# A change to a kernel

A Trainium2 kernel in Tile. Each change is traced through the code before it is run; then its result is given, and at the end why.

## The inputs

From the reference program:

~~~python
kernel_name = 'mk_gps_d2_gnn_r16_37ac4c'
~~~

The reference program's inputs, by name, type and shape:

~~~text
x: float32 [3125, 256]
src: int32 [103125]
dst: int32 [103125]
edge_type_8: int32 [103125]
L0_gnn_theta_w: float32 [256, 256]
L0_gnn_theta_b: float32 [256]
L0_gnn_phi_w: float32 [256, 256]
L0_gnn_phi_b: float32 [256]
L0_mix_W_qkv: float32 [256, 768]
L0_mix_b_qkv: float32 [768]
L0_mix_W_out: float32 [256, 256]
L0_mix_b_out: float32 [256]
L0_ffn_Wr: float32 [256, 8]
L0_ffn_br: float32 [8]
L0_ffn_W1: float32 [8, 256, 512]
L0_ffn_b1: float32 [8, 512]
L0_ffn_W2: float32 [8, 512, 256]
L0_ffn_b2: float32 [8, 256]
L0_ffn_gamma: float32 [256]
L0_ffn_beta: float32 [256]
L1_gnn_basis: float32 [4, 256, 256]
L1_gnn_comp: float32 [8, 4]
L1_gnn_loop_w: float32 [256, 256]
L1_gnn_h_bias: float32 [256]
L1_gnn_ln_gamma: float32 [256]
L1_gnn_ln_beta: float32 [256]
L1_mix_W_qkv: float32 [256, 384]
L1_mix_W_out: float32 [128, 256]
L1_mix_b_out: float32 [256]
L1_ffn_gamma: float32 [256]
L1_ffn_beta: float32 [256]
L1_ffn_Wr: float32 [256, 8]
L1_ffn_br: float32 [8]
L1_ffn_W1: float32 [8, 256, 512]
L1_ffn_b1: float32 [8, 512]
L1_ffn_W2: float32 [8, 512, 256]
L1_ffn_b2: float32 [8, 256]
~~~

## The kernel

This version passes the check below. Parts that the changes do not touch are left out, as marked.

~~~python
import math
from collections import deque
from contextlib import ExitStack
import concourse.bass as bass
import concourse.tile as tile
from concourse import mybir
from concourse.bass import ds
from concourse.masks import make_identity
from concourse._compat import with_exitstack
F32 = mybir.dt.float32
BF16 = mybir.dt.bfloat16
I32 = mybir.dt.int32
AF = mybir.ActivationFunctionType
ALU = mybir.AluOpType
AX = mybir.AxisListType
PSUM = bass.MemoryType.PSUM
DRAM = bass.MemoryType.DRAM
P = 128
D = 256
NN = 3125
NT = 25
NPAD = NT * P
LAST = NN - (NT - 1) * P
TE = 806
EPAD = TE * P
# ... lines 26 to 29 left out
NX = 8
# ... lines 31 to 39 left out
QUADS = tuple(slice(4 * q, 4 * q + 4) for q in range(6)) + (slice(24, 25),)
STRETCH = 416
CUTS = (1, 2, 4, 7, 10, 13, 16, 19, 22, 24, 25)
GROUPS = tuple(range(a, b) for a, b in zip(CUTS, CUTS[1:])) + (range(0, 1),)
# ... lines 44 to 49 stand in the diff
def rows(t):
    return LAST if t == NT - 1 else P
def chunks(n, most):
    k = -(-n // most)
    at = [n * i // k for i in range(k + 1)]
    return list(zip(at, at[1:]))
@with_exitstack
def gps_kernel(ctx: ExitStack, tc: tile.TileContext, a, out):
    nc = tc.nc
    V, S, G, PE = nc.vector, nc.scalar, nc.gpsimd, nc.tensor
    dram = ctx.enter_context(tc.tile_pool(name="dram", bufs=1, space=DRAM))
    keep = ctx.enter_context(tc.tile_pool(name="keep", bufs=1))
    small = ctx.enter_context(tc.tile_pool(name="small", bufs=6))
    work = ctx.enter_context(tc.tile_pool(name="work", bufs=2))
    ps_mm = ctx.enter_context(tc.tile_pool(name="ps_mm", bufs=4, space=PSUM))
    ps_tr = ctx.enter_context(tc.tile_pool(name="ps_tr", bufs=2, space=PSUM))
    ps_acc = ctx.enter_context(tc.tile_pool(name="ps_acc", bufs=1, space=PSUM))
# ... lines 67 to 70 left out
    xT = keep.tile([P, 2, NPAD], F32, name="xT")
# ... lines 72 to 84 left out
    ones_row = ones[0:1, :]
# ... lines 86 to 95 left out
    before = keep.tile([P, NX, NX], F32, name="before")
    G.iota(before, pattern=[[1, NX], [-1, NX]], base=0, channel_multiplier=0, allow_small_or_imprecise_dtypes=True)
    V.tensor_scalar(before, before, 0.0, None, op0=ALU.is_gt)
    def row_load(name, ap, n, pool):
        t = pool.tile([1, n], F32, name=name)
        S.dma_start(t, ap.rearrange("(o n) -> o n", o=1))
        return t
    def bcast_load(name, ap, n, pool):
        t = pool.tile([P, n], F32, name=name)
        S.dma_start(t, bass.AP(tensor=ap.tensor, offset=ap.offset, ap=[[0, P], [1, n]]))
        return t
    def mat_load(name, ap, pool, n, eng=None):
        k = ap.shape[0] // P
        t = pool.tile([P, k, n], F32, name=name)
        (eng or S).dma_start(t, ap.rearrange("(c p) n -> p c n", p=P))
        return t
    def stats(src, mv):
        st = small.tile([P, 6], F32, name="bnst")
        V.bn_stats(out=st, in_=src)
        V.bn_aggr(out=mv, in_=st)
# ... lines 116 to 119 left out
    def normalize(dst, src, mv, rs):
        V.tensor_scalar(dst, src, mv[:, 0:1], rs, op0=ALU.subtract, op1=ALU.mult)
    def evac(i, dst, src):
        if i % 2:
            V.tensor_copy(dst, src)
        else:
            S.copy(dst, src)
    def to_xT(t, src):
# ... lines 128 to 130 left out
        S.copy(xT[:, :, t * P : (t + 1) * P], pt)
    def tok_mm(ps, w, t, start=True, stop=True, lhs=None):
        lhs = xT if lhs is None else lhs
        for c in range(2):
            PE.matmul(
                ps, lhs[:, c, t * P : (t + 1) * P], w[:, c, :], start=start and c == 0, stop=stop and c == 1
            )
    def gather(dst, table, idx):
        G.indirect_dma_start(
            out=dst, out_offset=None, in_=table, in_offset=bass.IndirectOffsetOnAxis(ap=idx, axis=0)
        )
    def top2(lg, nt, pool):
# ... lines 143 to 147 left out
        V.tensor_tensor(gt, other, mine, op=ALU.is_gt)
        V.tensor_tensor(eq, other, mine, op=ALU.is_equal)
        V.tensor_tensor(eq, eq, before[:, None, :, :].to_broadcast(sh), op=ALU.mult)
        V.tensor_tensor(gt, gt, eq, op=ALU.add)
        rank = pool.tile([P, nt, NX], F32, name="t2_rank")
        V.reduce_sum(rank, gt, axis=AX.X)
        mx = pool.tile([P, nt, 1], F32, name="t2_mx")
        V.reduce_max(mx, lg, axis=AX.X)
        w = pool.tile([P, nt, NX], F32, name="t2_w")
        V.tensor_tensor(w, lg, mx.to_broadcast([P, nt, NX]), op=ALU.subtract)
        S.activation(w, w, AF.Exp)
        sel = pool.tile([P, nt, NX], F32, name="t2_sel")
        V.tensor_scalar(sel, rank, 1.5, None, op0=ALU.is_lt)
        V.tensor_tensor(w, w, sel, op=ALU.mult)
        sm = pool.tile([P, nt, 1], F32, name="t2_sum")
        V.reduce_sum(sm, w, axis=AX.X)
        V.reciprocal(sm, sm)
        V.tensor_tensor(w, w, sm.to_broadcast([P, nt, NX]), op=ALU.mult)
        return w, rank
    def softmax8(dst, src, pool):
        mx = pool.tile([P, 1], F32, name="s8_mx")
        V.reduce_max(mx, src, axis=AX.X)
        V.tensor_scalar(dst, src, mx, None, op0=ALU.subtract)
        sm = pool.tile([P, 1], F32, name="s8_sm")
        S.activation(dst, dst, AF.Exp, accum_out=sm)
        V.reciprocal(sm, sm)
        V.tensor_scalar(dst, dst, sm, None, op0=ALU.mult)
    def gather_at(dst, table, idx):
        G.indirect_dma_start(
            out=dst, out_offset=None, in_=table, in_offset=bass.IndirectOffsetOnAxis(ap=idx, axis=1)
        )
    def scatter(table, idx, src):
        G.indirect_dma_start(
            out=table, out_offset=bass.IndirectOffsetOnAxis(ap=idx, axis=0), in_=src, in_offset=None
        )
    def general():
# ... lines 184 to 189 left out
        xt_tok = xt.rearrange("p (t d) -> p t d", d=D)
# ... lines 191 to 206 left out
        def starts_of(dst_tile, ep, evp):
# ... lines 208 to 216 left out
            for g in range(NG):
                s = slice(g * GK, (g + 1) * GK)
# ... lines 219 to 251 left out
            V.tensor_tensor(st, run, tot, op=ALU.subtract)
            V.tensor_tensor(st, st, pc[:, :NT], op=ALU.add)
            V.tensor_tensor(st, st, cnt, op=ALU.subtract)
            return cnt, st
        def sort_edges(dst_i):
            sd = dram.tile([EPAD, 1], I32, name="sd")
            ss = dram.tile([EPAD, 1], I32, name="ss")
            sy = dram.tile([EPAD, 1], I32, name="sy")
            nxt = dram.tile([NPAD, 1], F32, name="nxt")
            with tc.tile_pool(name="srt", bufs=1) as sp:
                with tc.tile_pool(name="srt_h", bufs=1) as ep:
# ... lines 263 to 268 left out
                with tc.For_i(0, EPAD, P) as e0:
# ... lines 270 to 280 left out
                    V.reduce_sum(n_all, same, axis=AX.X)
                    V.tensor_tensor(same, same, earlier, op=ALU.mult)
                    n_bef = sp.tile([P, 1], F32, name="n_bef")
                    V.reduce_sum(n_bef, same, axis=AX.X)
# ... lines 285 to 336 left out
        with ExitStack() as l0x:
            l0w = l0x.enter_context(tc.tile_pool(name="l0w", bufs=1))
# ... lines 339 to 342 left out
            w_qkv = mat_load("w_qkv", a["m0_qkv"], l0w, 3 * D)
            b_qkv = row_load("b_qkv", a["m0_bqkv"], 3 * D, l0w)
# ... lines 345 to 349 left out
            with tc.tile_pool(name="e0", bufs=1) as e0p:
# ... lines 351 to 368 left out
                def node_index():
                    with tc.tile_pool(name="nix", bufs=1) as ep:
# ... lines 371 to 394 left out
                def mix_tile(t):
# ... lines 396 to 398 left out
                    pq = ps_mm.tile([P, 512], F32, name="mm")
                    tok_mm(pq, w_qkv[:, :, :512], t, stop=False)
                    PE.matmul(pq, ones_row, b_qkv[:, :512], start=False, stop=True)
                    pvv = ps_mm.tile([P, 512], F32, name="mm")
                    tok_mm(pvv[:, :D], w_qkv[:, :, 512:], t, stop=False)
                    PE.matmul(pvv[:, :D], ones_row, b_qkv[:, 512:], start=False, stop=True)
                    nm = small.tile([P, 2], F32, name="nm")
                    V.reduce_sum(nm, pq.rearrange("p (h d) -> p h d", h=2), axis=AX.X)
                    V.tensor_scalar(nm, nm, -1.0 / D, None, op0=ALU.mult)
                    ss = small.tile([P, 2], F32, name="ss")
                    q2 = m0.tile([P, D], F32, name="q2")
                    k2 = m0.tile([P, D], F32, name="k2")
# ... lines 411 to 414 left out
                    vs = m0.tile([P, D], F32, name="vs")
# ... lines 416 to 472 left out
                with tc.tile_pool(name="m0", bufs=2) as m0, tc.tile_pool(name="gp0", bufs=2) as gp:
                    last = edge_pass(gp, btab[:], src_i, pen, ALU.min, ALU.max, fill)
                    carry_over(last, c_pen, ALU.min, ALU.max, 0)
            fin = l0x.enter_context(tc.tile_pool(name="fin0", bufs=3))
# ... lines 477 to 506 left out
        with ExitStack() as f0x:
# ... lines 508 to 590 left out
            for g in range(7):
# ... lines 592 to 606 left out
                for j, t in enumerate(tiles):
                    py = ps_mm.tile([P, 512], F32, name="mm")
# ... lines 609 to 636 left out
        with ExitStack() as l1x:
            l1w = l1x.enter_context(tc.tile_pool(name="l1w", bufs=1))
# ... lines 639 to 661 left out
            def att_qk(g):
                n = min(512, NPAD - 512 * g)
                for w0, dstT in ((0, qT), (P, kT)):
                    pq = ps_mm.tile([P, 512], F32, name="mm")
# ... lines 666 to 677 left out
            def att_ctx(t):
                r = rows(t)
                pvv = ps_mm.tile([P, 512], F32, name="mm")
                tok_mm(pvv[:, :P], w1qkv[:, :, 2 * P :], t)
                vs = l1w.tile([P, P], F32, name="vs1", bufs=2)
# ... lines 683 to 701 left out
            with tc.tile_pool(name="gp1", bufs=2) as gp:
# ... lines 703 to 706 left out
            fin = l1x.enter_context(tc.tile_pool(name="fin1", bufs=3))
# ... lines 708 to 757 left out
            with tc.tile_pool(name="t2", bufs=1) as t2p:
                w_full, _ = top2(lg1, NT, t2p)
                V.tensor_copy(wf, w_full)
        with tc.tile_pool(name="f1", bufs=2) as f1:
            b2a = f1.tile([NX, D], F32, name="b2a", bufs=1)
            nc.sync.dma_start(b2a, a["f1_b2"])
            for e in range(NX):
# ... lines 765 to 768 left out
                for g in range(7):
# ... lines 770 to 789 left out
                    for j, t in enumerate(tiles):
                        py = ps_mm.tile([P, 512], F32, name="mm")
# ... lines 792 to 811 left out
    with ExitStack() as prx:
# ... lines 813 to 852 left out
        V.tensor_scalar(real, dval, float(NN), None, op0=ALU.is_lt)
# ... lines 854 to 917 left out
        V.tensor_scalar(half, dval, 0.5, None, op0=ALU.add)
        stretches = [None] * 7
        def signs_of(q):
            t = QUADS[q].start
            S.activation(
                signs[:, :TE], firsts[:, :TE], AF.Sign, bias=half[:, t : t + 1], scale=-1.0,
                accum_out=blk_n[:, q : q + 1],
            )
        def counts_of(q):
            t = QUADS[q].start
            V.tensor_scalar(
                junk[:, :TE], firsts[:, :TE], dval[:, t : t + 1], 0.0, op0=ALU.is_le, op1=ALU.add,
                accum_out=blk_n[:, q : q + 1],
# ... lines 931 to 940 left out
        def places_of(q):
            s = QUADS[q]
            for t in range(s.start, s.stop):
                V.tensor_scalar(
                    junk[:, :STRETCH], stretches[q], dval[:, t : t + 1], 0.0, op0=ALU.is_le, op1=ALU.add,
                    accum_out=in_blk[:, t : t + 1],
# ... lines 947 to 962 left out
        V.tensor_tensor(w_b, w_b, th0, op=ALU.subtract)
        idx2 = pre.tile([P, TE], I32, name="idx2")
        V.scalar_tensor_tensor(idx2, src_i, float(NX), typ_i, op0=ALU.mult, op1=ALU.add)
# ... lines 966 to 987 left out
        V.tensor_tensor(dg[:, NT - 1 :], en[:, 28:29], pe_[:, 6:7], op=ALU.subtract)
        V.tensor_tensor(dg, dg, real, op=ALU.mult)
# ... lines 990 to 992 left out
        V.tensor_tensor(key, key, real, op=ALU.mult)
# ... lines 994 to 1002 left out
        for c0 in range(0, NV * NT, 512):
            c1 = min(c0 + 512, NV * NT)
            for lhs, dst in ((ones_b, all_), (not_upto, own)):
                pc = ps_mm.tile([P, 512], F32, name="mm")
                PE.matmul(pc[:, : c1 - c0], lhs, hot_1[:, c0:c1], start=True, stop=True)
                S.copy(dst[:, c0:c1], pc[:, : c1 - c0])
# ... lines 1009 to 1025 left out
        V.tensor_tensor(big, dst_i, nxt_i, op=ALU.is_gt)
        V.reduce_sum(bad[:, 1:2], big, axis=AX.X)
        V.tensor_scalar(bad[:, 1:2], bad[:, 1:2], float(1 << 17), None, op0=ALU.mult)
        V.tensor_tensor(own_e, src_i, dst_i, op=ALU.is_equal)
        V.tensor_tensor(big, nxt_i, dst_i, op=ALU.is_gt)
        V.scalar_tensor_tensor(big, own_e, -1.0, big, op0=ALU.mult, op1=ALU.mult)
        V.reduce_sum(bad[:, 2:3], big, axis=AX.X)
# ... lines 1033 to 1035 left out
        V.tensor_tensor(cum, cum, own, op=ALU.add)
        masks(1)
        V.tensor_tensor(cum, cum, hot_1, op=ALU.mult)
        rank = pre.tile([P, NT], F32, name="rank")
        V.reduce_sum(rank, cum.rearrange("p (v t) -> p t v", t=NT), axis=AX.X)
# ... lines 1041 to 1045 left out
        V.tensor_scalar(r_hi, r_i, 7, None, op0=ALU.logical_shift_right)
# ... lines 1047 to 1062 left out
        V.reduce_sum(steps, fits, axis=AX.X)
        more = pre.tile([P, NT], F32, name="more")
        V.tensor_scalar(more, rank, P / 2 - 0.5, float(SPILL), op0=ALU.is_lt, op1=ALU.mult)
        V.tensor_tensor(steps, steps, more, op=ALU.add)
        V.tensor_tensor(steps, dg, steps, op=ALU.is_gt)
        V.reduce_sum(bad[:, 0:1], steps, axis=AX.X)
# ... lines 1069 to 1071 left out
        for t in range(NT):
            if t == 2:
                V.reduce_sum(bad[:, 0:1], pc[:, :3], axis=AX.X)
# ... lines 1075 to 1083 left out
    def fast():
# ... lines 1085 to 1095 left out
        def edge_pass(gp, table, idx, op, bg, after, groups, most, pace, own, acc_of, aside):
            credit = 0.0
            spill = None
            for g, tiles in enumerate(groups):
                accs = []
                left = sum(STEPS[t] for t in tiles)
                for t in tiles:
                    acc = acc_of(t)
                    for i, (k0, k1) in enumerate(chunks(STEPS[t], most)):
# ... lines 1105 to 1119 left out
                        rate = min(max(sum(c for c, _ in bg) / left, pace[0]), pace[1])
                        left -= k1 - k0
                        credit = min(credit, 0.0) + rate * (k1 - k0) if bg else 0.0
                        aside()
                        while bg and credit > 0.0:
                            cost, job = bg.popleft()
                            job()
                            credit -= cost
                    if t == NT - 1:
# ... lines 1129 to 1131 left out
                        S.copy(spill, pj[: P // 2, :D])
                    accs.append(acc)
# ... lines 1134 to 1137 left out
        xt_tok = xt.rearrange("p (t d) -> p t d", d=D)
# ... lines 1139 to 1142 left out
        f0k = f0h = f0b = None
        w1 = w2 = b1 = b2 = w_rel = basis = gam = bet = w_first = missed = guessed = part = inside = None
        pmean = [None]
        def begin():
            nonlocal f0k, f0h, f0b, w1, w2, b1, b2, w_rel, basis, gam, bet, w_first, missed, guessed, part, inside
            f0k = f0x.enter_context(tc.tile_pool(name="f0k", bufs=1, side="right"))
            f0h = f0x.enter_context(tc.tile_pool(name="f0h", bufs=2, side="right"))
# ... lines 1150 to 1166 left out
        def route(mean, key):
# ... lines 1168 to 1172 left out
            yield
# ... lines 1174 to 1176 left out
            yield from softmax8_(rw, lg, f0k)
# ... lines 1178 to 1183 left out
            yield from softmax8_(rw2[:, 0, :], rw, f0k)
            return top2(rw2, 1, f0k)
        def softmax8_(dst, src, pool):
            mx = pool.tile([P, 1], F32, name="s8_mx")
            V.reduce_max(mx, src, axis=AX.X)
            V.tensor_scalar(dst, src, mx, None, op0=ALU.subtract)
            sm = pool.tile([P, 1], F32, name="s8_sm")
            S.activation(dst, dst, AF.Exp, accum_out=sm)
            yield
            V.reciprocal(sm, sm)
            V.tensor_scalar(dst, dst, sm, None, op0=ALU.mult)
        def load_pair(pick):
# ... lines 1196 to 1199 left out
            V.reduce_sum(ei, tmp8, axis=AX.X)
# ... lines 1201 to 1207 left out
        def guess():
            S.copy(part, pmean[0])
            mean = f0k.tile([P, 2], F32, name="mean_a")
            S.activation(mean, pmean[0], AF.Copy, scale=1.0 / (SEEN * P))
            _, rank = yield from route(mean, "a")
            for i in range(2):
                V.tensor_scalar(guessed[:, i, :], rank[:, 0, :], float(i), None, op0=ALU.is_equal)
            load_pair(guessed)
        def settle():
# ... lines 1217 to 1219 left out
            w_full, rank = settled[:] = yield from route(mean, "b")
            tmp = f0k.tile([P, NX], F32, name="tmp_b")
            hit = f0k.tile([P, 2], F32, name="hit")
            V.tensor_tensor(tmp, guessed[:, 0, :], guessed[:, 1, :], op=ALU.add)
            V.scalar_tensor_tensor(tmp, rank[:, 0, :], 1.5, tmp, op0=ALU.is_lt, op1=ALU.mult)
            V.reduce_sum(hit[:, 0:1], tmp, axis=AX.X)
            V.tensor_scalar(missed, hit[0:1, 0:1], 1.5, None, op0=ALU.is_lt)
# ... lines 1227 to 1233 stand in the diff
                hT = hTs[i] = f0h.tile([P, FC, 3 * P], F32, name=f"hT0_{i}", bufs=1)
                for f in range(FC):
                    ph = ps_mm.tile([P, 512], F32, name="mm")
                    for c in range(2):
                        PE.matmul(
                            ph[:, :n], w1[:, i, c, f * P : (f + 1) * P], xT[:, c, at0 : at0 + n],
                            start=(c == 0), stop=(c == 1),
                        )
                    S.activation(hT[:, f, :n], ph[:, :n], AF.Gelu, bias=b1[:, i, f : f + 1])
        def hidden_products(ts, i):
            at0 = ts[0] * P
            ph = ps_mm.tile([P, 512], F32, name="mm")
            for f in range(FC):
                for c in range(2):
                    PE.matmul(
                        ph[:, f * P : (f + 1) * P], w1[:, i, c, f * P : (f + 1) * P], xT[:, c, at0 : at0 + P],
# ... lines 1250 to 1252 left out
        def hidden_gelus(ts, i, ph):
            hT = hTs[i] = f0h.tile([P, FC, 3 * P], F32, name=f"hT0_{i}", bufs=1)
            for f in range(FC):
                S.activation(hT[:, f, :P], ph[:, f * P : (f + 1) * P], AF.Gelu, bias=b1[:, i, f : f + 1])
        def outputs_a(ts):
            for j, t in enumerate(ts):
                py = pys[t] = pys[t] if t in pys else ps_mm.tile([P, 512], F32, name="mm")
                PE.matmul(py, ones_row, b2.rearrange("o i d -> o (i d)"), start=True, stop=True)
                for i in range(2):
                    for f in range(FC):
                        PE.matmul(
# ... lines 1264 to 1277 stand in the diff
            for b in range(1, 4):
                if b == 2:
                    yield
                V.scalar_tensor_tensor(
                    w, basis[:, b, :, :], comp[:, 4 * r + b : 4 * r + b + 1], w, op0=ALU.mult, op1=ALU.add
                )
        with ExitStack() as l0x:
            l0w = l0x.enter_context(tc.tile_pool(name="l0w", bufs=1))
# ... lines 1286 to 1294 left out
            def fetch(upto):
                ask(upto)
                for t in ORDER[fetched[0] : upto]:
                    row = nrows.pop(t)
# ... lines 1299 to 1304 left out
                    S.copy(x[:, t, :], row[:, :D])
# ... lines 1306 to 1308 left out
            with nc.allow_non_contiguous_dma(reason="a small matrix, turned round"):
# ... lines 1310 to 1314 left out
            w_own = mat_load("w_own", a["ph_T"], l0w, D)
            V.tensor_tensor(w_own, w_own, th_T, op=ALU.subtract)
            b_tm = l0w.tile([1, 2 * D], F32, name="b_tm")
            b_gnn, b_mix = b_tm[:, :D], b_tm[:, D:]
            S.dma_start(b_gnn, a["th_b"].rearrange("(o n) -> o n", o=1))
            S.dma_start(b_mix, a["m0_bout"].rearrange("(o n) -> o n", o=1))
            b_phi = row_load("b_phi", a["ph_b"], D, l0w)
            V.tensor_tensor(b_gnn, b_gnn, b_phi, op=ALU.add)
            gp = l0x.enter_context(tc.tile_pool(name="gp0", bufs=6))
# ... lines 1324 to 1331 stand in the diff
            S.dma_start(b_v, a["m0_bqkv"][2 * D :].rearrange("(c p) -> p c", p=P))
            def nodes_in(g):
                ask(5 * g + 5)
                yield
                mv = small.tile([P, 5, 2], F32, name="mv5")
                rs = small.tile([P, 5], F32, name="rs5")
                fetch(5 * g + 5)
                for j in range(5):
                    stats(x[:, 5 * g + j, :], mv[:, j, :])
                V.tensor_scalar(rs, mv[:, :, 1], EPS, None, op0=ALU.add)
                S.activation(rs, rs, AF.Sqrt)
# ... lines 1343 to 1348 stand in the diff
            pkv = ps_acc.tile([P, 2, D], F32, name="pkv", tag="acc2")
            pnk = [None]
            def mix_tile(t):
                if t == 0:
                    pnk[0] = ps_acc.tile([P, D], F32, name="pnk", tag="acc1")
                r = rows(t)
                pq = ps_mm.tile([P, 512], F32, name="mm")
# ... lines 1356 to 1374 stand in the diff
                V.tensor_scalar(k2, k2, ss[:, 1:2], None, op0=ALU.mult)
                sq = m0.tile([P, D], F32, name="sq")
                s4 = small.tile([P, 1], F32, name="s4")
                S.activation(sq, q2, AF.Square, scale=ss[:, 0:1], accum_out=s4)
                S.activation(s4, s4, AF.Sqrt)
                ksq = m0.tile([P, D], F32, name="ksq")
                S.activation(ksq, k2, AF.Square)
                for c in range(2):
                    PE.matmul(
                        pkv[:, c, :], vs[:r, c * P : (c + 1) * P], k2[:r, :],
# ... lines 1385 to 1387 left out
                yield
                V.tensor_scalar(s4, s4, 1e-12, None, op0=ALU.max)
                V.reciprocal(s4, s4)
                V.tensor_tensor(s4, s4, ss[:, 0:1], op=ALU.mult)
                V.tensor_scalar(q2, q2, s4, None, op0=ALU.mult)
                pt = ps_tr.tile([P, 2, P], F32, name="pt")
                for c in range(2):
                    PE.transpose(pt[:, c, :], q2[:, c * P : (c + 1) * P], ident)
                S.copy(xt_q[:, t, :, :], pt)
            u_mix = l0w.tile([P, 2, D], F32, name="u_mix")
            w_vo = w_tm[:, :, D:]
            def mix_weights():
# ... lines 1400 to 1409 left out
                yield
                V.tensor_copy(w_vo, pw.rearrange("p (m d) -> p m d", m=2))
                V.tensor_tensor(b_mix, b_mix, pr[0:1, :D], op=ALU.add)
            def mix_end():
                rn = m0.tile([P, D], F32, name="rn", bufs=1)
                S.activation(rn, pnk[0], AF.Sqrt)
                yield
                V.tensor_scalar(rn, rn, 1e-12, None, op0=ALU.max)
                V.reciprocal(rn, rn)
                kvT = m0.tile([P, 2, D], F32, name="kvT", bufs=1)
# ... lines 1420 to 1430 left out
                yield
# ... lines 1432 to 1434 left out
            class Fin0:
                def __init__(self, tiles, accs):
                    self.tiles, self.accs, self.k = tiles, accs, len(tiles)
                    self.mv = small.tile([P, 4, 2], F32, name="mv1")
                    self.rs = small.tile([P, 4], F32, name="rs1")
                    self.pa, self.po = {}, {}
                def products(self, j):
                    t = self.tiles[j]
                    po = self.po[j] = ps_tr.tile([P, D], F32, name="pt")
                    tok_mm(po, w_own, t)
                    pa = self.pa[j] = ps_mm.tile([P, 512], F32, name="mm")
                    tok_mm(pa, w_tm, t, stop=False)
# ... lines 1447 to 1450 left out
                    PE.matmul(pa, ones_row, b_tm, start=False, stop=True)
                def sums(self, j):
                    t, mg, pa = self.tiles[j], self.accs[j], self.pa.pop(j)
                    V.tensor_tensor(mg, mg, self.po.pop(j), op=ALU.max)
# ... lines 1455 to 1461 left out
                def norms(self):
                    V.reciprocal(self.rs[:, : self.k], self.rs[:, : self.k])
                    for j, t in enumerate(self.tiles):
                        if t in (1, SEEN + 1):
                            pmean[0] = ps_acc.tile([P, 2], F32, name="pmean", tag=f"acc{1 + (t > 1)}")
                        normalize(xt_tok[:, t, :], x[:, t, :], self.mv[:, j, :], self.rs[:, j : j + 1])
                        r = rows(t)
                        for c in range(2):
                            PE.matmul(
                                pmean[0][:, c : c + 1], xt_tok[:r, t, c * P : (c + 1) * P], ones[:r, 0:1],
# ... lines 1472 to 1474 left out
                        to_xT(t, xt_tok[:, t, :])
# ... lines 1476 to 1479 left out
                        if i > 0:
                            self.sums(i - 1)
                    out = [(5.0 if 0 < i < self.k else 2.5, lambda i=i: step(i)) for i in range(self.k + 1)]
                    return out + [(2.0 * self.k, self.norms)]
# ... lines 1484 to 1500 stand in the diff
                if last:
                    fin[0].accs = accs
# ... lines 1503 to 1519 stand in the diff
                fetch(2 + (pieces[0] + 3) // 5)
                ask(2 + (pieces[0] + 4) // 5)
            with tc.manual_schedule(engines={mybir.EngineType.DVE, mybir.EngineType.Pool}):
                edge_pass(
                    gp, btab[:], idx1, ALU.max, bg, after0, GROUPS, 4, (1.3, 1.3), None,
                    lambda t: accp.tile([P, D], F32, name="acc"), ahead,
                )
                while bg:
                    bg.popleft()[1]()
            ET = mybir.EngineType
            with tc.manual_schedule(engines={ET.DVE, ET.Pool, ET.PE, ET.Activation}):
                fin[0].sums(0)
                fin[0].norms()
                routing = settle()
                next(routing)
                ts = GROUPS[-1]
                phs = [hidden_products(ts, i) for i in range(2)]
                for _ in routing:
                    pass
# ... lines 1539 to 1544 stand in the diff
            pick = f0k.tile([P, 2, NX], F32, name="pick")
            for i in range(2):
                V.tensor_scalar(pick[:, i, :], rank[:, 0, :], float(i), None, op0=ALU.is_equal)
            load_pair(pick)
            tmp = f0k.tile([P, NX], F32, name="tmp_c")
            V.tensor_tensor(tmp, w_full[:, 0, :], pick[:, 0, :], op=ALU.mult)
            V.reduce_sum(w_first, tmp, axis=AX.X)
            for ts in GROUPS:
                k = len(ts)
                mv = small.tile([P, 4, 2], F32, name="mv1")
                rs = small.tile([P, 4], F32, name="rs1")
                for j, t in enumerate(ts):
                    stats(x[:, t, :], mv[:, j, :])
                rstd(mv[:, :k, :], rs[:, :k])
                for j, t in enumerate(ts):
                    normalize(xt_tok[:, t, :], x[:, t, :], mv[:, j, :], rs[:, j : j + 1])
# ... lines 1561 to 1566 stand in the diff
            tx.enter_context(tc.manual_schedule(engines={mybir.EngineType.DVE, mybir.EngineType.Pool}))
            tp = tx.enter_context(tc.tile_pool(name="tp", bufs=2))
            class Four:
                def __init__(self, tiles):
                    self.tiles, self.k = tiles, len(tiles)
                    self.s = slice(tiles[0], tiles[-1] + 1)
                def mixed(self, j):
                    t = self.tiles[j]
                    if j == 0:
                        self.z = tp.tile([P, 4, D], F32, name="z0")
                        self.mvz = small.tile([P, 4, 2], F32, name="mvz")
                        self.rsz = small.tile([P, 4], F32, name="rsz")
                    V.scalar_tensor_tensor(
                        self.z[:, j, :].rearrange("p (c n) -> p c n", c=2), xT[:, :, t * P : (t + 1) * P], w_first,
# ... lines 1581 to 1606 left out
                def steps(self):
                    at = range(self.k)
                    return [
                        [lambda j=j: self.mixed(j) for j in at], [lambda j=j: self.added(j) for j in at],
                        [lambda j=j: self.summed(j) for j in at], [lambda j=j: self.normed(j) for j in at],
                    ]
                def table(self, j, between):
# ... lines 1614 to 1616 left out
                    for b in range(4):
                        ph = ps_mm.tile([P, 512], F32, name="mm")
                        tok_mm(ph, w_rel[:, :, b * 512 : (b + 1) * 512], t)
# ... lines 1620 to 1628 left out
                    scattered.append(t)
# ... lines 1630 to 1636 left out
            def own_row(t):
                row = work.tile([P, D], F32, name="xn")
                gather(row, here.pop(t).rearrange("p (r d) -> (p r) d", r=NX), own_i[:, t : t + 1])
# ... lines 1640 to 1645 left out
            for four, after in zip(fours, fours[1:] + [None]):
                steps = after.steps() if after is not None else []
                each = -(-len(steps) // four.k)
                if four is fours[2]:
                    outputs_b(GROUPS[-1])
# ... lines 1651 to 1656 left out
        with ExitStack() as l1x:
            gp = l1x.enter_context(tc.tile_pool(name="gp1", bufs=5))
            l1w = l1x.enter_context(tc.tile_pool(name="l1w", bufs=1))
# ... lines 1660 to 1672 left out
            wr1 = mat_load("wr1", a["f1_Wr"], l1w, NX)
# ... lines 1674 to 1680 left out
            fin = l1x.enter_context(tc.tile_pool(name="fin1", bufs=1))
# ... lines 1682 to 1684 left out
            def load_expert(e, pool):
                w1s[e] = mat_load(f"w1_{e}", a["f1_W1"][e], pool, F, nc.sync)
                w2s[e] = mat_load(f"w2_{e}", a["f1_W2"][e], pool, D, nc.sync)
            kx = ExitStack()
            kp = kx.enter_context(tc.tile_pool(name="kp", bufs=1))
            w1qkv = mat_load("w1qkv", a["m1_qkv"], kp, 3 * P, nc.sync)
            w1o = kp.tile([P, D], F32, name="w1o")
            nc.sync.dma_start(w1o, a["m1_out"])
            bet1 = row_load("bet1", a["g1_beta"], D, kp)
# ... lines 1694 to 1702 left out
            def att_k(g):
                n = min(512, NPAD - 512 * g)
                pq = ps_mm.tile([P, 512], F32, name="mm")
                for c in range(2):
                    PE.matmul(
                        pq[:, :n], w1qkv[:, c, P : 2 * P], xT[:, c, 512 * g : 512 * g + n],
                        start=(c == 0), stop=(c == 1),
                    )
                S.copy(kT[:, 512 * g : 512 * g + n], pq[:, :n])
            def att_softmax():
                V.reduce_max(kmax, kT[:, :NN], axis=AX.X)
                V.tensor_scalar(kmax, kmax, -1.0, None, op0=ALU.mult)
                S.activation(kT[:, :NN], kT[:, :NN], AF.Exp, bias=kmax, accum_out=ksum)
                V.reciprocal(ksum, ksum)
                V.tensor_scalar(ksum, ksum, 32.0**-0.5, None, op0=ALU.mult)
            def att_ctx(t):
                r = rows(t)
                pvv = ps_mm.tile([P, 512], F32, name="mm")
                tok_mm(pvv[:, :P], w1qkv[:, :, 2 * P :], t)
                vs = kp.tile([P, P], F32, name="vs1", bufs=2)
                S.copy(vs, pvv[:, :P])
# ... lines 1724 to 1726 left out
                S.copy(ks[:r, :], pt[:r, 0, :])
                PE.matmul(pctx, vs[:r, :], ks[:r, :], start=(t == 0), stop=(t == NT - 1))
            def att_end():
# ... lines 1730 to 1739 left out
                S.copy(wqT, pt)
# ... lines 1741 to 1748 left out
            class Group:
                def __init__(self, tiles, accs):
                    self.tiles, self.accs = tiles, accs
                    self.k, self.s = len(tiles), slice(tiles[0], tiles[-1] + 1)
                    self.at0, self.n = tiles[0] * P, sum(rows(t) for t in tiles)
                    self.hT, self.wb = {}, {}
                def loops(self, a, b):
                    for j in range(a, min(b, self.k)):
                        pa = self.pa[j] = ps_mm.tile([P, 512], F32, name="mm")
                        tok_mm(pa, w_lu, self.tiles[j], stop=False)
                        PE.matmul(pa, ones_row, b_lu, start=False, stop=True)
                def gelus(self, a, b):
                    for j in range(a, min(b, self.k)):
                        t, mg, pa = self.tiles[j], self.accs[j], self.pa.pop(j)
# ... lines 1763 to 1765 left out
                def sums_a(self):
                    self.hh = fin.tile([P, 4, D], F32, name="hh")
                    self.mvh = [small.tile([P, 4, 2], F32, name=f"mvh{i}") for i in range(2)]
                    self.rsh = [small.tile([P, 4], F32, name=f"rsh{i}") for i in range(3)]
# ... lines 1770 to 1786 left out
                def states_b(self):
                    k, mvh, rsh = self.k, self.mvh, self.rsh
                    V.reciprocal(rsh[0][:, :k], rsh[0][:, :k])
                    for j, t in enumerate(self.tiles):
                        h = self.hh[:, j, :]
                        V.scalar_tensor_tensor(h, h, mvh[0][:, j, 0:1], gam1, op0=ALU.subtract, op1=ALU.mult)
# ... lines 1793 to 1810 left out
                def routes_a(self):
                    k, n = self.k, self.k * P
                    for c in range(2):
# ... lines 1814 to 1816 left out
                        S.activation(
                            xT[:, c, self.at0 : self.at0 + n], pt[:, :n], AF.Identity,
                            bias=betf[:, c : c + 1], scale=gamf[:, c : c + 1],
                        )
                    pl = ps_mm.tile([P, 512], F32, name="mm")
                    for c in range(2):
                        PE.matmul(
                            pl[:NX, :n], wr1[:, c, :], xT[:, c, self.at0 : self.at0 + n],
                            start=(c == 0), stop=(c == 1),
                        )
                    lgT = fin.tile([NX, 4 * P], F32, name="lgT")
                    S.activation(lgT[:, :n], pl[:NX, :n], AF.Identity, bias=br1)
# ... lines 1829 to 1831 left out
                def routes_b(self):
                    k = self.k
                    lg1 = fin.tile([P, 4, NX], F32, name="lg1")
                    V.tensor_copy(lg1[:, :k, :], self.pt[:, : k * NX].rearrange("p (j e) -> p j e", e=NX))
                    w_full, _ = top2(lg1[:, :k, :], k, fin)
                    V.tensor_copy(wf[:, self.s, :], w_full)
                def shares(self):
# ... lines 1839 to 1841 left out
                    self.wT = fin.tile([NX, 4 * P], F32, name="wT")
                    S.copy(self.wT[:, : self.k * P], pt[:NX, : self.k * P])
                def hidden(self, e):
                    n, at0 = self.n, self.at0
                    hT = self.hT[e] = f1.tile([P, FC, 4 * P], F32, name="hT1")
                    for f in range(FC):
                        ph = ps_mm.tile([P, 512], F32, name="mm")
                        for c in range(2):
                            PE.matmul(
                                ph[:, :n], w1s[e][:, c, f * P : (f + 1) * P], xT[:, c, at0 : at0 + n],
# ... lines 1852 to 1857 stand in the diff
                    )
                def share(self, e):
                    n, hT = self.n, self.hT[e]
                    wb = self.wb.pop(e)
                    V.tensor_tensor(
                        hT[:, :, :n], hT[:, :, :n], wb[:, None, :n].to_broadcast([P, FC, n]), op=ALU.mult
                    )
                def outputs(self, e):
                    n, hT = self.n, self.hT.pop(e)
                    if e == 0:
                        self.py = [ps_acc.tile([P, 512], F32, name=f"py{c}", tag=f"acc{c + 1}") for c in range(2)]
                        for c in range(2):
                            PE.matmul(
                                self.py[c][:, :n], b2a[:, c * P : (c + 1) * P], self.wT[:, :n], start=True, stop=False
                            )
                    for c in range(2):
                        for f in range(FC):
                            PE.matmul(
                                self.py[c][:, :n], w2s[e][:, f, c * P : (c + 1) * P], hT[:, f, :n],
                                start=False, stop=(e == NX - 1 and f == FC - 1),
                            )
                def end_a(self):
                    yT = fin.tile([P, 2, 4 * P], F32, name="yT")
                    for c in range(2):
                        S.copy(yT[:, c, : self.n], self.py[c][:, : self.n])
                    self.back = []
                    for j0 in range(0, self.k, 2):
                        pt = ps_tr.tile([P, 512], F32, name="pt")
                        self.back.append(pt)
                        two = self.tiles[j0 : j0 + 2]
                        for j, t in enumerate(two):
                            r, at = rows(t), (j0 + j) * P
                            for c in range(2):
                                PE.transpose(pt[:r, j * D + c * P : j * D + (c + 1) * P], yT[:, c, at : at + r], ident)
                def end_b(self):
                    leaving.extend((tick[0] + 9, t) for t in self.tiles)
                    for j0, pt in zip(range(0, self.k, 2), self.back):
                        two = self.tiles[j0 : j0 + 2]
                        if rows(two[-1]) == P:
                            d = x[:, two[0] : two[-1] + 1, :].rearrange("p t d -> p (t d)")
                            V.tensor_tensor(d, d, pt[:, : len(two) * D], op=ALU.add)
                        else:
                            for j, t in enumerate(two):
# ... lines 1901 to 1910 stand in the diff
                    k = self.k
                    first = [
                        (2.0, self.sums_a), (2.0, self.sums_b), (1.0, self.sums_c), (1.0, self.states_a),
                        (1.0, self.states_b), (1.0, self.states_c), (1.0, self.states_d), (4.0, self.routes_a),
# ... lines 1915 to 1934 left out
            bg = deque()
            for g in range(7):
                bg.append((1.6, lambda g=g: att_k(g)))
            bg.append((6.0, att_softmax))
            for t in range(NT):
# ... lines 1940 to 1945 stand in the diff
                first, rest, end = Group(tiles, accs).jobs()
                for i, job in enumerate(first):
                    bg.append(job)
                    if late and i in (0, 2, 3, 5, 6):
                        bg.append(late.pop(0))
                bg.extend(rest[:-3])
                late[:] = rest[-3:] + end
                if g == len(GROUPS1) - 1:
                    bg.extend(late)
# ... lines 1955 to 1965 left out
            with tc.manual_schedule(engines={mybir.EngineType.DVE, mybir.EngineType.Pool}):
                edge_pass(
                    gp, h_rows, idx2, ALU.add, bg, after1, GROUPS1, 4, (0.9, 1.3), lambda t: inits[t],
                    begin1, aside,
                )
                while bg:
                    bg.popleft()[1]()
# ... lines 1973 to 1979 left out
def _layouts(i):
# ... lines 1981 to 1988 left out
    return {
# ... lines 1990 to 1997 left out
        "m0_qkv": i["L0_mix_W_qkv"],
        "m0_bqkv": i["L0_mix_b_qkv"],
# ... lines 2000 to 2045 left out
~~~

## The check

Each version is built for the chip and then run in the instruction-level simulator with its race detector on. The run must end, and the outputs must be finite and agree with the reference within bounds. A version can fail by a data race, a semaphore race, a deadlock, NaN or inf, wrong values, a read of memory that it has not written, or a refusal by the build. The simulator fills memory that was never written with NaN and refuses most reads of bytes that still belong to an earlier tile. Tile gives a tile its slot at its first write; tiles of one tag take their slots in the order in which the code first writes them, while other ready work may be reordered; a deadlock over slots is found when the kernel is built. The race detector takes semaphore waits and drains, with what follows from them, as order. Queue order serves between TensorE's matmuls and transposes, except in the row-tile case below; on another engine it does not order a compute instruction's write after an earlier compute instruction's read, whatever the distance. It also counts as data races, when nothing orders them, two engines on one PSUM bank and 32-partition quadrant, reads included; two matmuls from different row tiles of one tiling mode into one bank and quadrant; and two Pool instructions in which different Q7 cores both read or both write the same 16 partitions, the cores being counted from each operand's start partition. A wait on an engine's compute instruction covers its earlier compute instructions. Most reads of SBUF or PSUM bytes last written under another tensor's name are refused, padding included.

## Change 1, to the kernel above

~~~diff
--- before.py
+++ after.py
@@ -44,6 +44,7 @@
 ORDER = (1, 2, 0) + tuple(range(3, 25))
 SURE = 3
 SEEN = GROUPS[SURE][-1]
+SECONDS = 6
 CUTS1 = (25, 23, 19, 15, 12, 9, 7, 5, 3, 2, 1, 0)
 STAY = 11
 GROUPS1 = tuple(range(b, a) for a, b in zip(CUTS1, CUTS1[1:]))
@@ -1227,7 +1228,7 @@
             V.tensor_tensor(tmp, w_full[:, 0, :], guessed[:, 0, :], op=ALU.mult)
             V.reduce_sum(w_first, tmp, axis=AX.X)
         settled = [None, None]
-        hTs, pys = {}, {}
+        hTs, pys, seconds = {}, {}, {}
         def hidden(ts):
             n, at0 = len(ts) * P, ts[0] * P
             for i in range(2):
@@ -1264,14 +1265,18 @@
                             py[:, i * D : (i + 1) * D], hTs[i][:, f, j * P : (j + 1) * P], w2[:, i, f, :],
                             start=False, stop=(f == FC - 1), skip_group_check=True,
                         )
+        def outputs_out(ts):
+            for t in ts:
+                py = pys.pop(t)
+                y1 = seconds[t] = f0h.tile([P, D], F32, name="y1", bufs=SECONDS)
+                S.copy(xT[:, :, t * P : (t + 1) * P], py[:, :D].rearrange("p (c n) -> p c n", c=2))
+                S.copy(y1, py[:, D:])
         def outputs_b(ts):
             for t in ts:
-                py = pys.pop(t)
-                y = py.rearrange("p (i c n) -> p i c n", i=2, c=2)
+                y1 = seconds.pop(t)
                 d = xT[:, :, t * P : (t + 1) * P]
-                S.copy(d, y[:, 0, :, :])
-                V.tensor_tensor(xt_tok[:, t, :], xt_tok[:, t, :], py[:, D:], op=ALU.add)
-                V.tensor_tensor(d, d, y[:, 1, :, :], op=ALU.subtract)
+                V.tensor_tensor(xt_tok[:, t, :], xt_tok[:, t, :], y1, op=ALU.add)
+                V.tensor_tensor(d, d, y1.rearrange("p (c n) -> p c n", c=2), op=ALU.subtract)
         def relation(r):
             w = w_rel[:, :, r * D : (r + 1) * D]
             V.tensor_scalar(w, basis[:, 0, :, :], comp[:, 4 * r : 4 * r + 1], None, op0=ALU.mult)
@@ -1324,8 +1329,16 @@
             m0x = ExitStack()
             m0w = m0x.enter_context(tc.tile_pool(name="m0w", bufs=1))
             m0 = m0x.enter_context(tc.tile_pool(name="m0", bufs=2))
-            w_qkv = mat_load("w_qkv", a["m0_qkv"], m0w, 3 * D)
-            b_qkv = row_load("b_qkv", a["m0_bqkv"], 3 * D, m0w)
+            w_qkv = m0w.tile([P, 2, 3 * D + 2], F32, name="w_qkv")
+            S.dma_start(w_qkv[:, :, : 3 * D], a["m0_qkv"].rearrange("(c p) n -> p c n", p=P))
+            b_qkv = m0w.tile([1, 3 * D + 2], F32, name="b_qkv")
+            S.dma_start(b_qkv[:, : 3 * D], a["m0_bqkv"].rearrange("(o n) -> o n", o=1))
+            for m in range(2):
+                at = slice(3 * D + m, 3 * D + m + 1)
+                V.reduce_sum(w_qkv[:, :, at], w_qkv[:, :, m * D : (m + 1) * D], axis=AX.X)
+                V.tensor_scalar(w_qkv[:, :, at], w_qkv[:, :, at], -1.0 / D, None, op0=ALU.mult)
+                V.reduce_sum(b_qkv[:, at], b_qkv[:, m * D : (m + 1) * D], axis=AX.X)
+                V.tensor_scalar(b_qkv[:, at], b_qkv[:, at], -1.0 / D, None, op0=ALU.mult)
             w_vT = mat_load("w_vT", a["m0_vT"], m0w, D)
             w_o = mat_load("w_o", a["m0_out"], m0w, D)
             b_v = m0w.tile([P, 2], F32, name="b_v")
@@ -1343,6 +1356,8 @@
                 yield
                 V.reciprocal(rs, rs)
                 for j in range(5):
+                    if j:
+                        yield
                     xn = work.tile([P, D], F32, name="xn")
                     normalize(xn, x[:, 5 * g + j, :], mv[:, j, :], rs[:, j : j + 1])
                     to_xT(5 * g + j, xn)
@@ -1356,19 +1371,15 @@
                 tok_mm(pq, w_qkv[:, :, :512], t, stop=False)
                 PE.matmul(pq, ones_row, b_qkv[:, :512], start=False, stop=True)
                 pvv = ps_mm.tile([P, 512], F32, name="mm")
-                tok_mm(pvv[:, :D], w_qkv[:, :, 512:], t, stop=False)
-                PE.matmul(pvv[:, :D], ones_row, b_qkv[:, 512:], start=False, stop=True)
-                yield
-                nm = small.tile([P, 2], F32, name="nm")
-                V.reduce_sum(nm, pq.rearrange("p (h d) -> p h d", h=2), axis=AX.X)
-                V.tensor_scalar(nm, nm, -1.0 / D, None, op0=ALU.mult)
+                tok_mm(pvv[:, : D + 2], w_qkv[:, :, 512:], t, stop=False)
+                PE.matmul(pvv[:, : D + 2], ones_row, b_qkv[:, 512:], start=False, stop=True)
                 ss = small.tile([P, 2], F32, name="ss")
-                q2 = m0.tile([P, D], F32, name="q2", bufs=3)
-                k2 = m0.tile([P, D], F32, name="k2", bufs=3)
-                S.activation(q2, pq[:, :D], AF.Square, bias=nm[:, 0:1], accum_out=ss[:, 0:1])
-                S.activation(k2, pq[:, D:], AF.Square, bias=nm[:, 1:2], accum_out=ss[:, 1:2])
-                vs = m0.tile([P, D], F32, name="vs", bufs=3)
-                S.copy(vs, pvv[:, :D])
+                q2 = m0.tile([P, D], F32, name="q2", bufs=5)
+                k2 = m0.tile([P, D], F32, name="k2", bufs=4)
+                vs = m0.tile([P, D + 2], F32, name="vs", bufs=4)
+                S.copy(vs, pvv[:, : D + 2])
+                S.activation(q2, pq[:, :D], AF.Square, bias=vs[:, D : D + 1], accum_out=ss[:, 0:1])
+                S.activation(k2, pq[:, D:], AF.Square, bias=vs[:, D + 1 :], accum_out=ss[:, 1:2])
                 yield
                 V.tensor_scalar(ss, ss, 1e-7, None, op0=ALU.add)
                 V.reciprocal(ss, ss)
@@ -1484,17 +1495,18 @@
             def staged(gen, costs):
                 return [(c, lambda: next(gen, None)) for c in costs]
             bg = deque(staged(mix_weights(), (3.0, 1.0)))
-            nodes = [staged(nodes_in(g), (1.0, 4.0, 6.0)) for g in range(5)]
+            nodes = [staged(nodes_in(g), (1.0, 4.0) + 5 * (1.2,)) for g in range(5)]
             bg.extend(nodes[0])
             mixing = [mix_tile(t) for t in range(NT)]
             def mix_step(i):
-                for back in (3, 2, 1, 0):
+                for back in (4, 2, 0):
                     if 0 <= i - back < NT:
                         next(mixing[i - back], None)
-            for i in range(NT + 3):
+            for i in range(NT + 4):
                 bg.append((7.0 if i < NT else 3.0, lambda i=i: mix_step(i)))
-                if i % 5 < 3 and i // 5 + 1 < 5:
-                    bg.append(nodes[i // 5 + 1][i % 5])
+                if i // 5 + 1 < 5:
+                    a0, a1 = ((0, 1), (1, 2), (2, 3), (3, 5), (5, 7))[i % 5]
+                    bg.extend(nodes[i // 5 + 1][a0:a1])
             bg.extend(staged(mix_end(), (2.0, 3.0, 1.0)))
             def after0(g, tiles, accs):
                 last = g == len(GROUPS) - 1
@@ -1503,17 +1515,22 @@
                     return
                 bg.extend(Fin0(tiles, accs).jobs())
                 if g == SURE:
-                    bg.extend(staged(guess(), (2.0, 1.0, 1.0, 1.0, 1.0, 1.0)))
+                    bg.extend(staged(guess(), (4.0, 3.0, 3.0, 2.0, 2.0, 2.0)))
                     for r in range(NX):
                         bg.extend(staged(relation(r), (1.5, 1.5)))
                 for ts in GROUPS[: g + 1] if g == SURE else [tiles] if g > SURE else []:
                     bg.append((5.0 * len(ts), lambda ts=ts: hidden(ts)))
-                    bg.append((4.0 * len(ts), lambda ts=ts: outputs_a(ts)))
-                    bg.append((1.0 * len(ts), lambda ts=ts: outputs_b(ts)))
+                    if waiting:
+                        bg.append(waiting.pop())
+                    bg.append((4.0 * len(ts), lambda ts=ts: (outputs_a(ts), outputs_out(ts))))
+                    waiting.append((1.0 * len(ts), lambda ts=ts: outputs_b(ts)))
+                if g == len(GROUPS) - 2:
+                    bg.append((4.0, lambda: None))
+                    bg.append(waiting.pop())
                 if g == len(GROUPS) - 2:
                     fin.append(Fin0(GROUPS[-1], None))
                     bg.append((2.5, lambda: fin[0].products(0)))
-            fin = []
+            fin, waiting = [], []
             pieces = [0]
             def ahead():
                 pieces[0] += 1
@@ -1539,6 +1556,7 @@
                 for i in range(2):
                     hidden_gelus(ts, i, phs[i])
                 outputs_a(ts)
+                outputs_out(ts)
         again = nc.values_load(missed[0:1, 0:1])
         with tc.If(again > 0):
             w_full, rank = settled
@@ -1561,6 +1579,7 @@
                     to_xT(t, xt_tok[:, t, :])
                 hidden(ts)
                 outputs_a(ts)
+                outputs_out(ts)
                 if ts != GROUPS[-1]:
                     outputs_b(ts)
         with ExitStack() as tx:
@@ -1852,6 +1871,8 @@
                                 start=(c == 0), stop=(c == 1),
                             )
                         S.activation(hT[:, f, :n], ph[:, :n], AF.Gelu, bias=b1[:, e, f : f + 1])
+                def weigh(self, e):
+                    n = self.n
                     wb = self.wb[e] = ps_tr.tile([P, 512], F32, name="pt")
                     PE.matmul(
                         wb[:, :n], ident[:NX, e : e + 1].to_broadcast([NX, P]), self.wT[:, :n], start=True, stop=True
@@ -1901,10 +1922,12 @@
                                 d = x[: rows(t), t, :]
                                 V.tensor_tensor(d, d, pt[: rows(t), j * D : (j + 1) * D], op=ALU.add)
                 def step(self, i):
+                    if 2 <= i <= NX + 1:
+                        self.share(i - 2)
                     if i < NX:
                         self.hidden(i)
                     if 1 <= i <= NX:
-                        self.share(i - 1)
+                        self.weigh(i - 1)
                     if i >= 2:
                         self.outputs(i - 2)
                 def jobs(self):
@@ -1940,6 +1963,7 @@
                 bg.append((1.7, lambda t=t: att_ctx(t)))
                 if t % 5 == 0:
                     bg.append((0.0, lambda e=t // 5: load_expert(e, wp)))
+            bg.append((20.0, lambda: None))
             bg.append((6.0, att_end))
             late = []
             def after1(g, tiles, accs):
~~~

### Trace

1. The hunks in order.
- `SECONDS = 6` is a new constant.
- A dict `seconds` joins `hTs` and `pys`.
- `outputs_out` is new. It pops `pys[t]`, allocates `y1` [P, 256] in `f0h` with 6 slots, and copies the PSUM halves to `xT` and `y1`. `outputs_b` now reads `y1`.
- `w_qkv` and `b_qkv` grow to 770 columns, with two negated-mean columns.
- `nodes_in` gains four yields.
- `mix_tile` takes the means from `pvv` columns 256 and 257. `vs` is [P, 258]; `q2`, `k2` and `vs` get 5, 4 and 4 slots.
- The queue costs change, and `mix_step` goes back (4, 2, 0).
- `after0` delays `outputs_b` through `waiting`.
- `outputs_out(ts)` is added after the settle code and inside `tc.If(again > 0)`.
- Layer 1 splits `weigh` from `hidden`, moves `share` one step later, and adds an idle job of cost 20.

2. Weight columns. For m=0, `at` is 768:769 and the input is columns 0:256; for m=1 they are 769:770 and 256:512. The reduce takes [P,2,256] to [P,2,1], all in SBUF. Two DMAs write columns 0:768 and the vector engine writes 768:770, so every column of `w_qkv[:, :, 512:]` (258 wide) is written. `pvv[:, : D + 2]` takes 258 fp32, or 1032 bytes, inside one 2 KiB bank. Is the mean right? x·(−ΣW/D) + (−Σb/D) equals −mean(q), which is what `nm` held. Start and stop flags still span the same output range. Correct.

3. The `bias` operands `vs[:, D : D + 1]` and `vs[:, D + 1 :]` are [P,1] in SBUF, written by the preceding `S.copy(vs, ...)`. The Trainium skill (VectorE page, DRAIN warning) reports that an unsynchronized ScalarE accumulator output used as the next `scale` is stale, so a semaphore is needed here. This is a tracked tile read after its write, and Tile generates that wait. The statistic operands are legal.

4. Yields of `nodes_in`: call 1 ends after `ask`, call 2 after the Sqrt, call 3 does j=0, and calls 4 to 7 do j=1..4. That is seven calls against costs 2+5=7. Slices (0,1),(1,2),(2,3),(3,5),(5,7) cover all seven. Group 1 ends after `mix_step(4)`, before `mix_step(5)` needs tile 5; group 4 ends after i=19, before tile 20. The counts agree.

5. Mixer rotation. `mix_tile` now has segments at steps t, t+2 and t+4. At step 4, tile 0 finishes before tile 4 starts, leaving q2 of tiles 1..4: four of 5 slots. `k2` and `vs` end at t+2, so two are held of 4. `ss` holds four of 6. A middle step, i=12, finishes tile 8, advances tile 10 and starts tile 12. The last step is i=28, 28−4=24, reached by `range(NT + 4)`. No slot cycle appears.

6. `waiting` in `after0`. At g=3 the groups are [1], [2,3], [4..6], [7..9]. The queue is hidden(1), outputs(1), hidden(2,3), b(1), outputs(2,3), hidden(4..6), b(2,3), and so on. Each later g pops the previous b. At g=9, tile 24 is output, then the idle job and b(24) follow. No more than 3 `y1` are held at once, against 6. Nothing is left in `waiting` for the last group; its b is the later `outputs_b(GROUPS[-1])`.

7. The last group is tile 0. Outside the branch, `outputs_a(ts)` writes `pys[0]`, then `outputs_out(ts)` pops it and sets `seconds[0]` to a tile Y_out, which `S.copy(y1, py[:, D:])` writes. The conditional body is then traced.

8. Which `y1` does the branch write for tile 0? The body runs `outputs_a(ts)`, and because `pys.pop(t)` already removed key 0, `pys[t] if t in pys else ps_mm.tile(...)` allocates anew. `outputs_out(ts)` then executes `seconds[t] = f0h.tile(...)`, a second tile Y_in, replacing Y_out in the Python dict. `if ts != GROUPS[-1]` skips `outputs_b` for it, so `seconds[0]` is Y_in when tracing leaves the If. The Python body is traced whatever the runtime value is.

9. Later, under `if four is fours[2]: outputs_b(GROUPS[-1])`, `y1 = seconds.pop(t)` yields Y_in. Its only write is in the conditional body. The previous version kept key 0 in `pys`, so branch and main path wrote the same PSUM tile; that link is gone.

10. Is the branch taken at run time? `missed` is `hit < 1.5`, and `hit` counts final top-two experts that were among the guessed pair. With both guessed, hit = 2 and missed = 0, so `again > 0` is false. The guess uses the first ten tiles processed, and the branch is a repair path. The actual routing cannot be computed from the print; a correct guess is the ordinary case. Y_in is then never written.

11. Could Y_in share Y_out's bytes and hold the right values by luck? There are 25 `y1` tiles outside and 25 inside. If slots rotate, Y_out is index 24, slot 0, and Y_in is index 49, slot 1. Even with equal slots, the bytes were last written under another tile's name, and such a read is refused. The first readers are `V.tensor_tensor(xt_tok..., y1, ...)` and the subtraction from `d`. Nothing closes this.

12. Is `f0h` still open there? It is entered in `f0x` beside `f0k`, in `begin`. The close of `f0x` is left out, and the finding does not need it.

13. Layer 1. Step 1 weighs e=0, step 2 shares it and then outputs it. At i=9, `share(7)` precedes `outputs(7)`. One `wb` of the two `ps_tr` slots is held between steps, and share precedes the next weigh. `n` is defined in `weigh`. Nothing breaks.

14. Space: about 4 KiB more in `m0` and 6 KiB in `f0h`. The total cannot be formed from the printed lines.

15. Weighing: mixer, node, queue and layer 1 changes hold. The fault is `seconds[0]` rebound inside the conditional. With the branch skipped, the read of `y1` after it meets bytes that this tile never wrote, a refusal in the simulator before any output comparison. Only a taken branch would hide it.

Verdict before the run: it reads memory that it has not written, or goes out of bounds (chance of passing: 9 in 100).

### Result

The version read memory that it had not written, or went out of bounds.

~~~text
RuntimeError: Attempt to read data for sbuf tensor y1_24790 (id: 2191) accessed memory that's potentially conflicting with
  - y1_23067 (line 1271, id: 2028)
~~~

## Trying a fix

Steps 8 to 11 found it: `y1_24790` (id 2191) is the `y1` rebound inside the skipped `tc.If`. Its bytes still belong to `y1_23067` (id 2028, line 1271 in `outputs_out`). The repair must make both paths write one tile; `outputs_out` covers both.

~~~diff
--- before.py
+++ after.py
@@ -1269,5 +1269,5 @@
             for t in ts:
                 py = pys.pop(t)
-                y1 = seconds[t] = f0h.tile([P, D], F32, name="y1", bufs=SECONDS)
+                y1 = seconds[t] = seconds[t] if t in seconds else f0h.tile([P, D], F32, name="y1", bufs=SECONDS)
                 S.copy(xT[:, :, t * P : (t + 1) * P], py[:, :D].rearrange("p (c n) -> p c n", c=2))
                 S.copy(y1, py[:, D:])
~~~

Only key 0 is still in `seconds` at the branch, so the branch rewrites the tile already filled outside and other tiles allocate anew. That tile holds one of 6 slots across the branch, leaving 5 for groups of at most 3. Earlier `pys[0]` crossed the same branch in a four-slot pool. The remaining risk is layer 1, whose later `share` and `weigh` the stopped run likely never reached. Chance of passing: 82 in 100.

The patched version passed the check.

The run confirms the cure in the simulator (not run on a chip): `outputs_out` now reuses `seconds[0]`, so the tile is written whether the branch runs or not. No added order is evident on the skipped path. Inside the branch one of the 6 `y1` slots stays held, leaving 5 to the other tiles. Layer 1 passed only as part of the whole, and whether the branch body ran is not shown.

## Why change 1 failed

The deciding rule is the stated check: most reads of SBUF or PSUM bytes last written under another tensor's name are refused, and this read of `y1` is one of them. Before the change, `pys[t] if t in pys else` made the branch and the main path write one tile, which protected the later `outputs_b(GROUPS[-1])`.

By the code a chip is not protected either (not run): with the branch skipped, tile 0's `xt_tok` and `xT` would take in whatever the slot last held. That is right only if the slot happens to be the one that the first `y1` of tile 0 had; the message does not say for which token tile `y1_23067` stands.

The trace in hindsight. The verdict before the run was right. Steps 8, 9 and 11 decided it: the rebinding of `seconds[0]`, its only write inside the branch, and the refusal under another tile's name.

Step 10 is false in "the first ten tiles processed": `GROUPS[0]` to `GROUPS[3]` hold tiles 1 to 9, nine tiles, matching `SEEN` = 9 in `scale=1.0 / (SEEN * P)`.

The same step guessed that the branch is normally skipped, as the routing cannot be computed from the print; the message fits that. The rotation to slots 0 and 1 in step 11 was conditional and stays unconfirmed. The left-out closing of `f0x` did not matter. That the patched version passes also settles the mixer, queue, layer 1 and space doubts for the version as a whole, in the simulator.

To carry over. When a Python dict hands tiles from code traced both outside and inside a runtime `If` to a reader after it, check that the entry left at the end names a tile written on both paths. A fresh allocation inside the `If`, in place of the reuse of an entry that is present, breaks this.
